# A change to a kernel

A Trainium2 kernel in raw Bass. Each change is traced through the code before it is run; then its result is given, and at the end why.

## The inputs

From the reference program:

~~~python
kernel_name = 'mk_audio_tower_d4_tok_aud1d256_r4_574c9d'
~~~

The reference program's inputs, by name, type and shape:

~~~text
x: float32 [64, 4000]
L0_attn_Wq: float32 [64, 64]
L0_attn_bq: float32 [64]
L0_attn_Wk: float32 [64, 64]
L0_attn_bk: float32 [64]
L0_attn_Wv: float32 [64, 64]
L0_attn_bv: float32 [64]
L0_attn_Wo: float32 [64, 64]
L0_attn_bo: float32 [64]
L0_ffn_Wr: float32 [64, 8]
L0_ffn_br: float32 [8]
L0_ffn_W1: float32 [8, 64, 128]
L0_ffn_b1: float32 [8, 128]
L0_ffn_W2: float32 [8, 128, 64]
L0_ffn_b2: float32 [8, 64]
L0_ffn_gamma: float32 [64]
L0_ffn_beta: float32 [64]
L1_attn_W_Q: float32 [64, 64]
L1_attn_W_K: float32 [64, 64]
L1_attn_W_V: float32 [64, 64]
L1_ffn_ln1_w: float32 [64]
L1_ffn_ln2_w: float32 [64]
L1_ffn_wq: float32 [64, 64]
L1_ffn_wk: float32 [32, 64]
L1_ffn_wv: float32 [32, 64]
L1_ffn_wo: float32 [64, 64]
L1_ffn_router_w: float32 [8, 64]
L1_ffn_w1: float32 [8, 170, 64]
L1_ffn_w2: float32 [8, 64, 170]
L1_ffn_w3: float32 [8, 170, 64]
L2_attn_W_embed: float32 [3, 192, 64]
L2_attn_b_embed: float32 [3, 192]
L2_attn_W_out: float32 [64, 192]
L2_attn_b_out: float32 [64]
L2_ffn_attention_mask: float32 [8, 1, 1, 1024]
L2_ffn_wr: float32 [64, 1]
L2_ffn_br: float32 [1]
L2_ffn_w1: float32 [64, 256]
L2_ffn_b1: float32 [256]
L2_ffn_w2: float32 [256, 64]
L2_ffn_b2: float32 [64]
L3_attn_Wqkv: float32 [64, 1536]
L3_attn_Wout: float32 [512, 64]
L3_attn_bout: float32 [64]
L3_ffn_gate_w: float32 [64, 8]
L3_ffn_gate_b: float32 [8]
L3_ffn_w1: float32 [8, 64, 256]
L3_ffn_b1: float32 [8, 256]
L3_ffn_w2: float32 [8, 256, 64]
L3_ffn_b2: float32 [8, 64]
~~~

## The kernel

This version passes the check below. Parts that the changes do not touch are left out, as marked.

~~~python
import math
from contextlib import ExitStack
import numpy as np
import concourse.bass as bass
from concourse import mybir
F32 = mybir.dt.float32
BF16 = mybir.dt.bfloat16
ALU = mybir.AluOpType
ACT = mybir.ActivationFunctionType
AX = mybir.AxisListType
BATCH, SAMPLES = 64, 4000
C = 64
POINTS = 4 * (SAMPLES - 1) + 1
T = (POINTS - 64) // 64 + 1
PT = 125
OFF = T - PT
ROWS = (OFF, PT)
PAIRS = BATCH // 2
EXPERTS = 8
NEG = -1.0e30
# ... lines 21 to 26 stand in the diff
    "att0.loaded": 2,
    "att0.m_done": 2,
    "att0.max_ready": 8,
    "att0.mean_stored": 2,
    "att0.qm_ready": 2,
    "att0.s_done": 8,
# ... lines 33 to 44 left out
    "att1.s_done": 8,
    "att1.st_done": 8,
    "att1.stored": 2,
    "att1.vec": 4,
    "att2.const_loaded": 5,
# ... lines 50 to 67 stand in the diff
    "att3.scaled": 16,
    "att3.stored": 2,
    "att3.v0_ready": 2,
    "att3.v1_ready": 2,
    "att3.v_done": 2,
# ... lines 73 to 121 left out
class Event:
# ... lines 123 to 126 left out
        self.per = PER.get(self.key, 1)
# ... lines 128 to 130 left out
    def one(self):
        self.fired += 1
        return self.sem, self.unit
    def after(self, i, k=None):
        k = self.per - 1 if k is None else k
        return self.sem, (i * self.per + (self.per + k + 2)) * self.unit
    def before(self, i):
        return self.sem, (i * self.per + (self.per + 1)) * self.unit
    def lagging(self, i):
        return self.sem, (i * self.per + 1) * self.unit
    def latest(self, i):
        return self.after(i, (self.fired - 1) % self.per)
# ... lines 143 to 146 left out
        self.per = PER.get(self.key, 1)
        self.fired = 0
    def one(self, u):
        self.fired += 1
        return self.sems[u], 16
    def after(self, n, u):
        return self.sems[u], (n - u) * (8 * self.per) + 16 * self.per + self.start
    def lagging(self, n, u):
        return self.sems[u], (n - u) * (8 * self.per) + 16
class Stage:
# ... lines 157 to 162 left out
    def __exit__(self, *e):
# ... lines 164 to 168 left out
        sems = [x for s in self.events.values() for x in (s.sems if isinstance(s, TransferEvents) else [s.sem])]
# ... lines 170 to 172 left out
    def event(self, name, dma=False, bodies=1):
        s = self.events[name] = Event(self.nc, self.name, name, 16 if dma else 1)
        s.loops = bodies
        return s
    def transfers(self, name, bodies=BODIES, start=16):
# ... lines 178 to 180 left out
    def sb(self, name, shape, dt=F32):
        return self.ctx.enter_context(self.nc.sbuf_tensor(f"{self.name}_{name}", shape, dt))
    def held(self, engine):
        gate = self.gates.get(engine.engine)
        if gate is None:
            gate = self.gates[engine.engine] = self.nc.alloc_semaphore(
                name=f"{self.name}_held_{len(self.gates)}")
        engine.sem_inc(gate, 1)
# ... lines 189 to 204 left out
def load_pair(sp, tile, dram, i, width=C):
# ... lines 206 to 209 left out
def store_pair(sp, dram, tile, i, width=C):
# ... lines 211 to 214 left out
class Norm:
    def __init__(self, st, rows, groups, bodies=1, name="norm"):
# ... lines 217 to 222 left out
        self.expo = st.sb(name + "_exponent", [rows, groups])
# ... lines 224 to 227 left out
    def center(self, v, i, x, chain):
        v.reduce_sum(self.sum[:, :], x, AX.X).then_inc(*chain.one())
        v.wait_ge(*chain.latest(i))
        v.tensor_scalar(self.sum[:, :], self.sum[:, :], -1.0 / C, None, ALU.mult).then_inc(*chain.one())
        v.wait_ge(*chain.latest(i))
        v.tensor_tensor(self.xc[:, :, :], x, bc(self.sum[:, :], C), ALU.add).then_inc(*self.centered.one())
    def scale(self, v, i, k, x, out, eps, chain):
# ... lines 235 to 252 left out
def stage_tokenizer(nc, A, h):
# ... lines 254 to 262 left out
    with Stage(nc, "tok") as st:
# ... lines 264 to 276 left out
        bias = st.sb("bias", [128, 4])
        pI = st.psum("pI", [128, 2, 512])
        pM = st.psum("pM", [128, 2, 512])
        const_loaded = st.event("const_loaded", dma=True)
# ... lines 281 to 295 left out
        with st.block() as block:
# ... lines 297 to 353 left out
            def _(a):
                a.wait_ge(*memset_done.after(0))
                for s in range(SLOTS):
                    if s < GROUPS:
# ... lines 358 to 364 left out
                        a.activation(gauss[:, u, :], gauss[:, u, :], ACT.Exp, bias=bias[:, 2:3],
                                     scale=-0.5).then_inc(*kernels_done.one())
# ... lines 367 to 439 left out
def pipelined(engine, front, main, steps=None):
# ... lines 441 to 448 left out
class HalfNorm:
    def __init__(self, st, bodies, name="norm", rows=PT, groups=4, ways=1, about=True):
# ... lines 451 to 457 left out
        self.expo = st.sb(name + "_exponent", shape)
# ... lines 459 to 496 left out
    def scale(self, g, n, out, way=0):
# ... lines 498 to 500 left out
def waves(engine, parts, steps, period=2):
# ... lines 502 to 517 left out
def since(n, first):
    return not isinstance(n, int) or n >= first
def upto(n):
    return min(n, PAIRS - 1) if isinstance(n, int) else n
def streamed(sp, ahead, keep, store, lead=4):
# ... lines 523 to 539 left out
    def __init__(self, st, twice=False, tiles=2, rows=PT):
        self.st, self.twice = st, twice
        self.tiles = tiles
# ... lines 543 to 545 left out
        self.xT = st.sb("xT", [C + 1, 2, 2, T])
        self.H1 = st.sb("H1", [rows, 2, tiles, 2, C])
        self.ident = st.sb("ident", [128, 128])
        self.norm = Norm(st, rows, 2 * tiles, bodies=BODIES)
        self.pX = st.psum("pX", [C * (1 + twice), 2, 256])
        self.const_loaded = st.event("const_loaded", dma=True)
# ... lines 552 to 557 left out
        self.xT_ready = st.event("xT_ready", bodies=BODIES)
        self.h_ready = st.event("h_ready", bodies=BODIES)
# ... lines 560 to 563 left out
    def stream(self, sp, src, dst, beside=None, after=None):
# ... lines 565 to 611 left out
    def transpose(self, pe, n, u):
        pe.wait_ge(*self.xn_ready.after(n))
        pe.wait_ge(*self.xT_ready.before(n))
        self.st.held(pe)
        transpose_rows(pe, self.pX, self.xn[:, u, :, :, :], self.ident).then_inc(*self.xT_done.one())
# ... lines 617 to 621 left out
        ins = self.norm.scale(v, n, 0, self.norm.xc[:, :, :], g4(self.xn[:, u, :, :, 0:C]), 1e-5, self.front_vec)
# ... lines 623 to 635 left out
def const(sp, signal, dst, src):
    sp.dma_start(dst, src).then_inc(*signal.one())
# ... lines 638 to 647 left out
        self.earlier = st.sb("rank_earlier", [rows, EXPERTS * EXPERTS])
# ... lines 649 to 664 left out
def stage_attention0(nc, A, h, mean_dram):
    H, D = 4, 16
    DV = D + 1
    ROOM = 128 // H
    STEPS = 8
    WAVES = 8
    with Stage(nc, "att0") as st:
        norm = HalfNorm(st, bodies=WAVES)
# ... lines 673 to 677 left out
        ident = st.sb("ident", [128, 128])
        ident16 = st.sb("ident16", [128, 128], BF16)
# ... lines 680 to 682 left out
        wo = st.sb("wo", [2 * C, 2 * C])
        bqk = st.sb("bqk", [128, 2])
        bv = st.sb("bv", [PT, 2 * H * DV])
        bo = st.sb("bo", [PT, C])
        xT = st.sb("xT", [2 * C, 2, T])
        qT = st.sb("qT", [128, 2, 2, T])
        kT = st.sb("kT", [128, 2, 2, T])
        qmT = st.sb("qmT", [128, 2, T])
        V = st.sb("V", [PT, 2, 2, 2 * H, 32])
# ... lines 692 to 696 left out
        oT = st.sb("oT", [2 * C, T])
        mean = st.sb("mean", [2 * C, 2 * PAIRS])
        pX = st.psum("pX", [128, 512])
        pQ = st.psum("pQ", [128, 2, 512])
        pS = st.psum("pS", [PT, 4, 512])
        pO = st.psum("pO", [128, 512])
        const_loaded = st.event("const_loaded", dma=True)
# ... lines 704 to 1007 left out
        ident = st.sb("ident", [128, 128])
# ... lines 1009 to 1027 left out
        const_loaded = st.event("const_loaded", dma=True)
# ... lines 1029 to 1131 left out
def stage_ffn0(nc, A, h, extra, gates, chosen):
    E, F = EXPERTS, 128
    STEPS, PERIOD, WAVES = 4, 8, 16
    with Stage(nc, "ffn0") as st:
        norm = HalfNorm(st, bodies=WAVES)
# ... lines 1137 to 1139 left out
        ident = st.sb("ident", [128, 128])
# ... lines 1141 to 1145 left out
        xT = st.sb("xT", [2 * C, T])
        hT = st.sb("hT", [F, 2, 2, T])
        yT = st.sb("yT", [2 * C, T])
# ... lines 1149 to 1154 left out
        scaled = st.sb("scaled", [PT, 4, C])
# ... lines 1156 to 1160 left out
        const_loaded = st.event("const_loaded", dma=True)
        memset_done = st.event("memset_done")
        loaded = st.transfers("loaded", bodies=WAVES)
        weights = st.transfers("weights", bodies=WAVES)
# ... lines 1165 to 1389 left out
LOW = T + PT
def stage_retention1(nc, A, h):
    STEPS, WAVES, ROUNDS = 4, 4, 6
    with Stage(nc, "ret1") as st:
        norm = HalfNorm(st, bodies=WAVES)
# ... lines 1395 to 1398 left out
        ident = st.sb("ident", [128, 128])
# ... lines 1400 to 1402 left out
        xT = st.sb("xT", [2 * C, T])
        turn = st.sb("turn", [2 * C, 2, 2, T])
        qkT = st.sb("qkT", [2 * C, 2, T])
        V = st.sb("V", [PT, 2, 2, 2, C])
# ... lines 1407 to 1411 left out
        pO = st.psum("pO", [PT, 512])
        const_loaded = st.event("const_loaded", dma=True)
# ... lines 1414 to 1569 left out
def stage_attention1(nc, A, h, hx_dram, flatT_dram, mix_dram):
    H, D, KV = 4, 16, 2
# ... lines 1572 to 1574 left out
    STEPS, PERIOD, WAVES = 8, 4, 12
    with Stage(nc, "att1") as st:
        norm = HalfNorm(st, bodies=WAVES, ways=2)
# ... lines 1578 to 1583 left out
        ident = st.sb("ident", [128, 128])
        ident16 = st.sb("ident16", [128, 128], BF16)
        mask = st.sb("mask", [PT, 2, LOW])
        mask16 = st.sb("mask16", [PT, 2, LOW], BF16)
        wqk = st.sb("wqk", [2 * C, 4, 128])
        wv = st.sb("wv", [2 * C, 2 * KV * D])
        wo = st.sb("wo", [2 * C, 2 * C])
# ... lines 1591 to 1594 left out
        xT = st.sb("xT", [2 * C, 2, T])
        turn = st.sb("turn", [128, 2, 2, 2, T])
        qT = st.sb("qT", [128, 2, 2, T])
        kT = st.sb("kT", [128, PERIOD, 2, T])
        qmT = st.sb("qmT", [128, 2, T])
        V = st.sb("V", [PT, 2, 2, 2 * KV, 32])
# ... lines 1601 to 1604 left out
        of = st.sb("of", [PT, 4 * H, D])
        oT = st.sb("oT", [2 * C, T])
# ... lines 1607 to 1619 left out
        pQ = st.psum("pQ", [128, 2, 512])
        pS = st.psum("pS", [PT, 4, 512])
        pO = st.psum("pO", [128, 512])
        const_loaded = st.event("const_loaded", dma=True)
# ... lines 1624 to 2091 left out
        self.st = st
# ... lines 2093 to 2097 left out
    def split(self, e, n, u, x):
        top, low = slice(0, C), slice(C, 2 * C)
        hm, hl, rest = (y.rearrange("c (b t) -> c b t", b=2) for y in (self.hm[:, u, :], self.hl[:, u, :],
                                                                       self.rest[:, :]))
        def link(ins):
            ins.then_inc(*self.chain.one())
            e.wait_ge(*self.chain.latest(n))
            self.st.held(e)
        e.wait_ge(*self.ready.before(n))
        self.st.held(e)
        link(e.tensor_copy(hl, x))
        link(e.tensor_tensor(rest, x, hl, ALU.subtract))
        link(e.tensor_copy(hm[top], hl[top]))
        link(e.tensor_copy(hm[low], rest[low]))
        link(e.tensor_tensor(rest[low], rest[low], hm[low], ALU.subtract))
        e.tensor_copy(hl[low], rest[low]).then_inc(*self.ready.one())
# ... lines 2114 to 2126 left out
        ident = st.sb("ident", [128, 128])
# ... lines 2128 to 2131 left out
        yT = st.sb("yT", [2 * C, T])
# ... lines 2133 to 2135 left out
        const_loaded = st.event("const_loaded", dma=True)
# ... lines 2137 to 2143 left out
        y_done = st.event("y_done", bodies=BODIES)
        yT_ready = st.event("yT_ready", bodies=BODIES)
        turned = st.event("turned", bodies=BODIES)
        h_ready = st.event("h_ready", bodies=BODIES)
# ... lines 2148 to 2227 left out
                    def outputs(first):
                        if first == 0:
                            pe.wait_ge(*yT_ready.before(n))
                        pe.wait_ge(*hid_ready.after(n))
                        st.held(pe)
                        for k in range(first, first + NCH // 2):
                            for b in range(2):
                                ins = pe.matmul(pY[b * C:(b + 1) * C, 0:T], w2[:, k, :], hT[:, u, k, b, :],
                                                start=(k == 0), stop=(k == NCH - 1))
                        if first:
                            ins.then_inc(*y_done.one())
# ... lines 2239 to 2282 left out
def stage_attention2(nc, A, h):
    TH, HEADS, W = T // 3, 3, 192
    WC = W // 2
    SCALE = C ** -0.5
    STEPS, WAVES = 4, 6
    GR = 2 * HEADS
    EVEN = TH // 16 * 16
    with Stage(nc, "att2") as st:
        norm = HalfNorm(st, bodies=WAVES, rows=TH, groups=GR)
# ... lines 2292 to 2295 left out
        ident = st.sb("ident", [128, 128])
        we = st.sb("we", [WC, HEADS, 2, C])
        be = st.sb("be", [WC, HEADS, 2])
        wo = st.sb("wo", [WC, 2, C])
        bo = st.sb("bo", [TH, C])
# ... lines 2301 to 2303 left out
        bias = st.sb("bias", [TH, HEADS, 2, C])
        xT = st.sb("xT", [2 * C, 2, T])
        AT = st.sb("AT", [2 * C, 2, HEADS, TH])
        V = st.sb("V", [TH, 2, 2, HEADS * C])
# ... lines 2308 to 2310 left out
        PTr = st.sb("PTr", [TH, GR * TH])
# ... lines 2312 to 2318 left out
        pP = st.psum("pP", [TH, 512])
        pO = st.psum("pO", [TH, 512])
        const_loaded = st.event("const_loaded", dma=True)
        memset_done = st.event("memset_done")
        folded = st.event("folded")
        weights = st.event("weights")
# ... lines 2325 to 2339 left out
        with st.block() as block:
# ... lines 2341 to 2417 left out
            def _(pe):
                pe.wait_ge(*const_loaded.after(0))
                for hd in range(HEADS):
                    for b in range(2):
                        r = slice(b * C, (b + 1) * C)
                        at = slice(hd * C, (hd + 1) * C)
# ... lines 2424 to 2477 left out
                def ends(n, u, step):
# ... lines 2479 to 2485 left out
                    if step == 2:
# ... lines 2487 to 2490 left out
                        for b in range(2):
                            for hd in range(HEADS):
                                g = b * HEADS + hd
                                at = (2 * hd + b) * C
# ... lines 2495 to 2499 left out
            def _(a):
# ... lines 2501 to 2510 left out
                def soft(n, u, step):
                    if step == 1:
# ... lines 2513 to 2516 left out
                        for b in range(2):
                            for hd in range(HEADS):
                                g = b * HEADS + hd
                                ins = a.activation(P[:, u, g, :], pS[:, b, hd * TH:(hd + 1) * TH], ACT.Exp,
                                                   bias=nb[:, g:g + 1], accum_out=den[:, u, hd, b:b + 1])
# ... lines 2522 to 2575 left out
def stage_depths2(nc, A, h):
    F, KEEP = 256, int(0.5 * T) - 1
    STEPS, WAVES, ROUNDS = 4, 4, 6
    with Stage(nc, "mod2") as st:
        norm = HalfNorm(st, bodies=WAVES)
# ... lines 2581 to 2584 left out
        ident = st.sb("ident", [128, 128])
# ... lines 2586 to 2592 left out
        xT = st.sb("xT", [2 * C, T])
# ... lines 2594 to 2599 left out
        yT = st.sb("yT", [2 * C, T])
# ... lines 2601 to 2608 left out
        const_loaded = st.event("const_loaded", dma=True)
# ... lines 2610 to 2618 left out
        with st.block() as block:
# ... lines 2620 to 2651 left out
            def _(g):
                g.wait_ge(*memset_done.after(0))
                def pre(n, u, step):
# ... lines 2655 to 2660 left out
                    if step == 3:
# ... lines 2662 to 2664 left out
                        norm.scale(g, n, g4(xn[:, u, :, :, :])).then_inc(*xn_ready.one())
# ... lines 2666 to 2681 left out
            def _(pe):
# ... lines 2683 to 2709 left out
                def main(n, u, step):
# ... lines 2711 to 2720 left out
                    if step == 1:
                        pe.wait_ge(*hid_ready.after(n))
                        pe.wait_ge(*yT_ready.before(n))
# ... lines 2724 to 2728 left out
                        ins.then_inc(*y_done.one())
                    if step == 2:
                        pe.wait_ge(*yT_ready.after(n))
# ... lines 2732 to 2735 left out
                        ins.then_inc(*turned.one())
                waves(pe, (lambda n, u, step: None, proj, main), STEPS)
            @block.scalar
            def _(a):
                a.wait_ge(*const_loaded.after(0))
                def proj(n, u, step):
                    if step == 0:
                        a.wait_ge(*xT_done.after(n))
                        a.wait_ge(*hid_done.before(n))
                        a.activation(xT[:, :], pX[:, 0:T], ACT.Copy).then_inc(*xT_ready.one())
                    if step == 1:
# ... lines 2747 to 2750 left out
                        a.activation(W[:, u, :, :], pW[:, :, 0:T], ACT.Identity, bias=br[:, 0:1]).then_inc(
                            *w_ready.one())
                        a.wait_ge(*hid_done.after(n))
                        if since(n, 2):
                            a.wait_ge(*y_done.after(n - 2))
                        for k in range(2):
                            ins = a.activation(hT[:, u, k, :, :], pH[:, :, k * T:(k + 1) * T], ACT.Gelu_apprx_tanh,
                                               bias=b1[:, k:k + 1])
                        ins.then_inc(*hid_ready.one())
                def main(n, u, step):
                    if step == 1:
                        a.wait_ge(*y_done.after(n))
                        a.wait_ge(*turned.before(n))
                        a.activation(yT[:, :], pY[:, 0:T], ACT.Identity, bias=b2[:, 0:1]).then_inc(*yT_ready.one())
                waves(a, (lambda n, u, step: None, proj, main), STEPS)
            @block.vector
            def _(v):
                v.memset(norm.expo[:, :], -0.5).then_inc(*memset_done.one())
# ... lines 2769 to 2776 left out
                def main(n, u, step):
# ... lines 2778 to 2792 left out
                    if step == 3:
# ... lines 2794 to 2799 left out
                        v.wait_ge(*turned.after(n))
# ... lines 2801 to 2804 left out
def stage_attention3(nc, A, h):
    H, D, KNN = 8, 64, 32
    HP = H // 2
    STEPS, PLACES = 2 * HP, 6
    WAVES = 6
    SCALE = D ** -0.5
    TAKEN = -3.0e38
    with Stage(nc, "att3") as st:
        norm = HalfNorm(st, bodies=WAVES)
        F = st.sb("F", [PT, 2, 2, 2, C])
        X = st.sb("X", [PT, 2, 2, 2, C])
        xn = st.sb("xn", [PT, 2, 2, C])
# ... lines 2817 to 2824 stand in the diff
        xT = st.sb("xT", [2 * C, 2, T])
        sqT = st.sb("sqT", [2 * C, T])
        near = st.sb("near", [PT, 2, 2, T])
# ... lines 2828 to 2870 stand in the diff
                    st.held(sp)
                    for ins in load_pair(sp, F[:, u, :, :, :], h, n):
# ... lines 2873 to 2887 left out
            def _(g):
                g.wait_ge(*memset_done.after(0))
                def pre(n, u, x):
                    s, place = divmod(x, PLACES)
                    if place == 5:
# ... lines 2893 to 2899 left out
                        if s == 5:
                            g.wait_ge(*xT_done.before(n))
                            norm.scale(g, n, g4(xn[:, :, :, :])).then_inc(*xn_ready.one())
                    if s == 7 and place == 1:
                        g.wait_ge(*xT_ready.after(n))
                        g.wait_ge(*d_done.before(n))
                        g.tensor_tensor(sqT[:, :], xT[:, u, :], xT[:, u, :], ALU.mult).then_inc(*sq_ready.one())
                def scale(n, j, c):
                    own = P[:, j % 2, c, :, :]
                    g.wait_ge(*rden_ready.after(n, 2 * j + c))
                    g.tensor_tensor(own, own, bc(rden[:, j % 2, c, :], T), ALU.mult).then_inc(*scaled.one())
                def main(n, u, x):
                    s, place = divmod(x, PLACES)
                    if place in (0, 3) and s >= 1:
                        scale(n, s - 1, place // 3)
                def post(n, u, x):
                    s, place = divmod(x, PLACES)
                    if place in (0, 3) and s == 0:
                        scale(n, STEPS - 1, place // 3)
                waves(g, (pre, nothing, main, post), STEPS * PLACES)
# ... lines 2920 to 2933 stand in the diff
                                               xn[0:ROWS[t], t, :, :].rearrange("p b c -> p (b c)"),
                                               ident[0:ROWS[t], 0:ROWS[t]])
# ... lines 2936 to 2942 stand in the diff
                                r = slice(b * C, (b + 1) * C)
                                pe.matmul(pQ[0:PT, b, t * T:(t + 1) * T], xT[r, u, t * OFF:t * OFF + PT], xT[r, u, :],
                                          start=True, stop=False)
                            for b in range(2):
                                r = slice(b * C, (b + 1) * C)
                                ins = pe.matmul(pQ[0:PT, b, t * T:(t + 1) * T], half[r, :], sqT[r, :], start=False,
                                                stop=True)
# ... lines 2950 to 2973 stand in the diff
                        pe.wait_ge(*qk_ready.after(n, s))
# ... lines 2975 to 2989 stand in the diff
                        pe.matmul(pS[:, 2 * (s % 2) + c, 0:2 * T], ident16[0:PT, 0:PT],
                                  mask16[:, u, b, :, :].rearrange("p t n -> p (t n)"), start=True, stop=True)
                    for t in range(2):
# ... lines 2993 to 2999 stand in the diff
                def turn(n, j, c):
                    pe.wait_ge(*scaled.after(n, 2 * j + c))
                    pe.wait_ge(*pt_ready.after(n, 2 * j + c - 1))
                    st.held(pe)
                    for t in range(2):
                        for kt in range(2):
                            ins = pe.transpose(pP[0:PT, kt * T + t * OFF:kt * T + t * OFF + ROWS[t]],
                                               P[0:ROWS[t], j % 2, c, t, kt * OFF:kt * OFF + PT],
                                               ident[0:ROWS[t], 0:ROWS[t]])
                    ins.then_inc(*pt_done.one())
# ... lines 3010 to 3016 stand in the diff
                    st.held(pe)
# ... lines 3018 to 3027 stand in the diff
                    if place == 1:
                        scores(n, u, s)
# ... lines 3030 to 3033 left out
                def post(n, u, x):
                    s, place = divmod(x, PLACES)
                    if place in (0, 3) and s < 2:
# ... lines 3037 to 3064 stand in the diff
                        a.wait_ge(*xT_done.after(n))
# ... lines 3066 to 3075 stand in the diff
                        a.wait_ge(*v_done.after(n, s - 2))
                        a.activation(V[:, u, s - 2, 0, :], pQ[0:PT, 0, :], ACT.Copy).then_inc(*v0_ready.one())
                def exps(n, j, c):
                    r = j % 2
                    a.wait_ge(*max_ready.after(n, 2 * j + c))
                    a.wait_ge(*pt_done.after(n, 2 * (j - 2) + c))
                    for t in range(2):
                        ins = a.activation(P[:, r, c, t, :], pS[:, 2 * r + c, t * T:(t + 1) * T], ACT.Exp,
                                           bias=nb[:, r, c, t:t + 1], accum_out=den[:, r, c, t:t + 1])
                    ins.then_inc(*exp_ready.one())
                def evict(n, j, c):
# ... lines 3087 to 3115 stand in the diff
                        return
                    if s == 0:
                        v.wait_ge(*loaded.after(n, u))
# ... lines 3119 to 3139 left out
                def proj(n, u, x):
# ... lines 3141 to 3143 left out
                    if place == 5 and s in (2, 3):
                        if since(n, 2):
                            v.wait_ge(*o_done.after(n - 2))
                        v.wait_ge(*v_done.after(n, s - 2))
                        v.tensor_copy(V[:, u, s - 2, 1, :], pQ[0:PT, 1, :]).then_inc(*v1_ready.one())
                    if place == 5 and s == 7:
                        if since(n, 2):
                            v.wait_ge(*s_done.after(n - 2))
# ... lines 3152 to 3154 left out
                def invert(n, j, c):
                    r = j % 2
                    v.wait_ge(*exp_ready.after(n, 2 * j + c))
                    v.wait_ge(*scaled.after(n, 2 * (j - 2) + c))
                    v.reciprocal(rden[:, r, c, :], den[:, r, c, :]).then_inc(*rden_ready.one())
                def main(n, u, x):
                    s, place = divmod(x, PLACES)
                    if place in (2, 3):
                        c = place - 2
                        v.wait_ge(*s_done.after(n, 2 * s + c))
                        v.wait_ge(*exp_ready.after(n, 2 * (s - 2) + c))
                        v.tensor_reduce(nb[:, s % 2, c, :], pS[:, 2 * (s % 2) + c, 0:2 * T].rearrange(
# ... lines 3167 to 3183 stand in the diff
                        v.wait_ge(*stored.lagging(n, u))
                        v.tensor_tensor(H1[:, u, :, :, :].rearrange("p t b c -> p (t b c)"), pQ[0:PT, 1, 0:256],
                                        X[:, u, :, :, :].rearrange("p t b c -> p (t b c)"), ALU.add).then_inc(
                            *h_ready.one())
                waves(v, (pre, proj, main, post), STEPS * PLACES)
def stage_switch3(nc, A, h, mix_dram, out):
# ... lines 3190 to 3193 left out
    STEPS, PLACES, PERIOD = E, 5, 4
    WAVES, ROUNDS = 8, 12
    with Stage(nc, "sw3") as st:
        norm = HalfNorm(st, bodies=WAVES)
# ... lines 3198 to 3201 left out
        ident = st.sb("ident", [128, 128])
# ... lines 3203 to 3208 left out
        one = st.sb("one", [1, PT])
        first = st.sb("first", [PT, E])
        upto_f = st.sb("upto", [PT, PT])
# ... lines 3212 to 3214 left out
        xT = st.sb("xT", [2 * C, PERIOD, T])
# ... lines 3216 to 3234 left out
        const_loaded = st.event("const_loaded", dma=True)
# ... lines 3236 to 3249 left out
        with st.block() as block:
# ... lines 3251 to 3322 left out
            def _(g):
                g.wait_ge(*memset_done.after(0))
                def pre(n, u, x):
                    s, place = divmod(x, PLACES)
                    if place == 3:
# ... lines 3328 to 3334 left out
                        if s == 6:
                            g.wait_ge(*xT_done.before(n))
                            norm.scale(g, n, g4(xn[:, :, :, :])).then_inc(*xn_ready.one())
# ... lines 3338 to 3352 left out
            def _(pe):
                pe.wait_ge(*const_loaded.after(0))
                pe.wait_ge(*memset_done.after(0))
                def gate(n, u, x):
# ... lines 3357 to 3368 left out
                    if s == 1:
                        pe.wait_ge(*xT_ready.after(n))
                        st.held(pe)
                        for t in range(2):
                            at = slice(t * 2 * E, (t + 1) * 2 * E)
# ... lines 3374 to 3376 left out
                    if s == 4:
# ... lines 3378 to 3385 left out
                        both, b0, b1 = slice(0, 2 * E), slice(0, E), slice(E, 2 * E)
# ... lines 3387 to 3406 left out
                def outputs(n, e):
                    pe.wait_ge(*hid_ready.after(n, 2 * e + 1))
                    pe.wait_ge(*z_ready.after(n, e - 2))
                    st.held(pe)
                    for k in (2 * e, 2 * e + 1):
                        for b in range(2):
                            ins = pe.matmul(pY[b * C:(b + 1) * C, e % 2, 0:T], w2[:, k, :], hT[:, k % 4, b, :],
                                            start=(k % 2 == 0), stop=(k % 2 == 1))
                    ins.then_inc(*y_done.one())
# ... lines 3416 to 3470 left out
            def _(v):
# ... lines 3472 to 3542 left out
                def post(n, u, x):
# ... lines 3544 to 3563 left out
                    if place == 4 and s == 4:
                        v.wait_ge(*turned.after(n))
# ... lines 3566 to 3594 left out
def interpolation_taps():
# ... lines 3596 to 3611 left out
    both = np.zeros((36, (T + 1) // 2, 2, 64), f)
# ... lines 3613 to 3671 left out
def kernel(**inputs):
# ... lines 3673 to 3677 left out
    given = {k: _np.asarray(v) for k, v in inputs.items()}
    x = given.pop("x")
    arrays = dict(constants())
    turned = _np.concatenate([x[:, :1], x[:, :1], x], axis=1).T
    arrays["x_turned"] = _np.concatenate([turned, _np.zeros_like(turned[0:2])], axis=0)
    for name, a in given.items():
# ... lines 3684 to 3687 left out
        if name == "L0_ffn_W1":
            each = _np.concatenate([_np.concatenate([a, a], axis=1), given["L0_ffn_W2"]], axis=2)
            both = _np.zeros((8, 8, 128, 384), _np.float32)
# ... lines 3691 to 3702 left out
        if name == "L2_ffn_wr":
            arrays["wr_wide"] = _np.broadcast_to(a, (64, PT))
        if name == "L2_ffn_br":
            arrays["mod2_br"] = a.reshape(1)
        if name == "L2_ffn_b1":
            arrays["mod2_b1"] = a.reshape(2, 128).T
# ... lines 3709 to 3715 stand in the diff
    arrays["att0_wv"] = diagonal(per_head(given["L0_attn_Wv"].T, 4, 17))
    arrays["att0_wo"] = diagonal(given["L0_attn_Wo"].T)
    arrays["att0_bqk"] = _np.stack([per_head(given["L0_attn_bq"], 4), per_head(given["L0_attn_bk"], 4, 32, 1.0)], 1)
    arrays["att0_bv"] = _np.tile(per_head(given["L0_attn_bv"], 4, 17, 1.0), 2)
# ... lines 3720 to 3724 left out
            wide.append(twice(per_head(rows.reshape(64, 64).T, 4)))
    arrays["att1_wqk"] = _np.concatenate(wide, 1)
    arrays["att1_wv"] = diagonal(given["L1_ffn_wv"].T)
# ... lines 3728 to 3733 stand in the diff
        turns += [given[name], given[name].reshape(64, 32, 2)[:, :, ::-1].reshape(64, 64)]
    arrays["ret1_w"] = _np.concatenate([diagonal(a) for a in turns + [given["L1_attn_W_V"]]], 1)
    arrays["sw3_wg"] = diagonal(given["L3_ffn_gate_w"])
    arrays["sw3_bg"] = _np.tile(given["L3_ffn_gate_b"], 2)
    arrays["sw3_b2"] = twice(given["L3_ffn_b2"].T)
    arrays["att1_ones"] = (_np.arange(128) % 32 == 16).astype(_np.float32)[:, None]
    arrays = {f"in_{k}": _np.ascontiguousarray(a) for k, a in arrays.items()}
    A = {k[3:]: nc.dram_tensor(k, a.shape, _mybir.dt.from_np(a.dtype), kind="ExternalInput").ap()
         for k, a in arrays.items()}
# ... lines 3743 to 3746 left out
~~~

## The check

Each version is built for the chip and then run in the instruction-level simulator with its race detector on. The run must end, and the outputs must be finite and agree with the reference within bounds. A version can fail by a data race, a semaphore race, a deadlock, NaN or inf, wrong values, a read of memory that it has not written, or a refusal by the build. The simulator fills memory that was never written with NaN and refuses most reads of bytes that still belong to an earlier tile.

## Change 1, to the kernel above

~~~diff
--- before.py
+++ after.py
@@ -21,6 +21,10 @@
 BODIES = 4
 TRANSPOSED = ("L2_attn_W_out",)
 PER = {
+    "att3.const_loaded": 5,
+    "att3.yT_ready": 2,
+    "att3.qk_ready": 5,
+    "att3.qk_done": 5,
     "att0.const_loaded": 8,
     "att0.exp_ready": 8,
     "att0.kept": 2,
@@ -50,18 +54,14 @@
     "att2.kept": 6,
     "att2.loaded": 6,
     "att2.stored": 6,
-    "att3.const_loaded": 7,
     "att3.exp_ready": 16,
     "att3.kept": 2,
     "att3.loaded": 2,
     "att3.max_ready": 16,
     "att3.near_ready": 2,
-    "att3.oT_ready": 8,
     "att3.o_done": 8,
     "att3.pt_done": 16,
     "att3.pt_ready": 16,
-    "att3.qk_done": 8,
-    "att3.qk_ready": 8,
     "att3.rden_ready": 16,
     "att3.rounds": 16,
     "att3.s_done": 16,
@@ -2817,8 +2817,12 @@
         H1 = st.sb("H1", [PT, 2, 2, 2, C])
         ident = st.sb("ident", [128, 128])
         ident16 = st.sb("ident16", [128, 128], BF16)
-        w = st.sb("w", [2 * C, 3 * H * D])
+        wT = st.sb("wT", [128, 3, HP, C])
         wo = st.sb("wo", [128, HP, C])
+        wqk = st.sb("wqk", [2 * C, H * C])
+        wvo = st.sb("wvo", [2 * C, H * C])
+        both = st.sb("both", [2 * C, 2 * C])
+        fold = st.sb("fold", [2 * C, C])
         bo = st.sb("bo", [2 * C, 1])
         diag = st.sb("diag", [PT, 2, T])
         half = st.sb("half", [2 * C, PT])
@@ -2828,43 +2832,43 @@
         top8 = st.sb("top8", [PT, 2, 2, 8])
         mask16 = st.sb("mask16", [PT, 2, 2, 2, T], BF16)
         qT = st.sb("qT", [128, 2, HP, 2, T])
-        kT = st.sb("kT", [128, 2, HP, 2, T])
+        kT = st.sb("kT", [128, 2, 2, T])
         V = st.sb("V", [PT, 2, 2, 2, H * D])
         nb = st.sb("nb", [PT, 2, 2, 2])
         P = st.sb("P", [PT, 2, 2, 2, T])
         den = st.sb("den", [PT, 2, 2, 2])
         rden = st.sb("rden", [PT, 2, 2, 2])
         PTr = st.sb("PTr", [PT, 2, 2, 2 * T])
-        oT = st.sb("oT", [128, 2, HP, 2, T])
-        yT = st.sb("yT", [2 * C, T])
+        yT = st.sb("yT", [2 * C, 2, T])
         pQ = st.psum("pQ", [128, 2, 512])
         pS = st.psum("pS", [PT, 4, 512])
         pP = st.psum("pP", [128, 512])
         pO = st.psum("pO", [128, 512])
         const_loaded = st.event("const_loaded", dma=True)
         memset_done = st.event("memset_done")
+        folded = st.event("folded")
+        weights = st.event("weights")
         loaded = st.transfers("loaded", bodies=WAVES)
         kept = st.transfers("kept", bodies=WAVES)
         stored = st.transfers("stored", bodies=WAVES)
         names = """xn_ready xT_done xT_ready sq_ready d_done near_ready rounds mask_ready qk_done qk_ready v_done
-            v0_ready v1_ready s_done max_ready exp_ready rden_ready scaled pt_done pt_ready o_done oT_ready y_done
-            yT_ready turned h_ready"""
+            v0_ready v1_ready s_done max_ready exp_ready rden_ready scaled pt_done pt_ready o_done yT_ready turned
+            h_ready"""
         (xn_ready, xT_done, xT_ready, sq_ready, d_done, near_ready, rounds, mask_ready, qk_done, qk_ready, v_done,
-         v0_ready, v1_ready, s_done, max_ready, exp_ready, rden_ready, scaled, pt_done, pt_ready, o_done, oT_ready,
-         y_done, yT_ready, turned, h_ready) = (st.event(x, bodies=WAVES) for x in names.split())
+         v0_ready, v1_ready, s_done, max_ready, exp_ready, rden_ready, scaled, pt_done, pt_ready, o_done, yT_ready,
+         turned, h_ready) = (st.event(x, bodies=WAVES) for x in names.split())
         def nothing(n, u, x):
             pass
-        def latest(event, n, k):
-            return event.after(n, k) if not isinstance(n, int) or n < PAIRS else event.after(PAIRS - 1)
+        def latest(event, n):
+            return event.after(upto(n))
         with st.block() as block:
             @block.sync
             def _(sp):
                 cl = const_loaded
                 const(sp, cl, ident[:, :], A["const_ident"])
-                for b in range(2):
-                    const(sp, cl, w[b * C:(b + 1) * C, :], A["L3_attn_Wqkv"])
-                    const(sp, cl, bo[b * C:(b + 1) * C, :], A["L3_attn_bout"].rearrange("(c o) -> c o", o=1))
                 const(sp, cl, wo[:, :, :], A["L3_attn_Wout"].rearrange("(k n) c -> n k c", k=HP))
+                const(sp, cl, wT[:, :, :, :], A["att3_WT"].rearrange("(p k n) c -> n p k c", p=3, k=HP))
+                const(sp, cl, bo[0:C, :], A["L3_attn_bout"].rearrange("(c o) -> c o", o=1))
                 const(sp, cl, diag[:, :, :], A["const_self"])
                 def ahead(n, u):
                     sp.wait_ge(*norm.centered.lagging(n))
@@ -2920,14 +2924,26 @@
             @block.tensor
             def _(pe):
                 pe.wait_ge(*const_loaded.after(0))
+                for hp in range(HP):
+                    at = slice(hp * C, (hp + 1) * C)
+                    for b in range(2):
+                        o = slice(b * C, (b + 1) * C)
+                        for c in range(2):
+                            r = slice(c * D, (c + 1) * D)
+                            pe.matmul(pQ[o, c, at], wT[r, 0, hp, :], wT[r, 1, hp, :], start=True, stop=True)
+                        for c, bank in ((0, pP), (1, pO)):
+                            r = slice(c * D, (c + 1) * D)
+                            ins = pe.matmul(bank[o, at], wT[r, 2, hp, :], wo[r, hp, :], start=True, stop=True)
+                ins.then_inc(*folded.one())
                 pe.wait_ge(*memset_done.after(0))
+                pe.wait_ge(*weights.after(0))
                 def pre(n, u, x):
                     s, place = divmod(x, PLACES)
                     if place != 5:
                         return
                     if s == 6:
                         pe.wait_ge(*xn_ready.after(n))
-                        pe.wait_ge(*qk_ready.after(n - 1, 6))
+                        pe.wait_ge(*qk_ready.after(n - 1))
                         st.held(pe)
                         for t in range(2):
                             ins = pe.transpose(pQ[:, 0, t * OFF:t * OFF + ROWS[t]],
@@ -2936,7 +2952,8 @@
                         ins.then_inc(*xT_done.one())
                     if s == 7:
                         pe.wait_ge(*sq_ready.after(n))
-                        pe.wait_ge(*qk_ready.after(n - 1, 7))
+                        if since(n, 3):
+                            pe.wait_ge(*h_ready.after(n - 3))
                         st.held(pe)
                         for t in range(2):
                             for b in range(2):
@@ -2950,24 +2967,19 @@
                         ins.then_inc(*d_done.one())
                 def proj(n, u, x):
                     s, place = divmod(x, PLACES)
-                    if place == 2:
+                    if place == 2 and s < 5:
                         if s == 0:
                             pe.wait_ge(*near_ready.after(n))
-                        elif s in (3, 4):
+                        elif s >= 3:
                             pe.wait_ge(*v0_ready.after(n, s - 3))
                             pe.wait_ge(*v1_ready.after(n, s - 3))
-                        elif s == 5 and since(n, 2):
-                            pe.wait_ge(*yT_ready.after(n - 2))
-                        elif s == 6 and since(n, 2):
-                            pe.wait_ge(*h_ready.after(n - 2))
-                        elif s == 7:
-                            pe.wait_ge(*latest(xT_ready, n + 1, 0))
-                        pe.wait_ge(*qk_ready.after(n, s - 1))
-                        st.held(pe)
-                        at = (s % 2) * H * D + (s // 2) * 128
+                        if s:
+                            pe.wait_ge(*qk_ready.after(n, s - 1))
+                        st.held(pe)
                         for b in range(2):
                             r = slice(b * C, (b + 1) * C)
-                            ins = pe.matmul(pQ[:, b, 0:T], w[r, at:at + 128], xT[r, u, :], start=True, stop=True)
+                            ins = pe.matmul(pQ[:, b, 0:T], wqk[r, s * 128:(s + 1) * 128] if s < HP else both[r, :],
+                                            xT[r, u, :], start=True, stop=True)
                         ins.then_inc(*qk_done.one())
                     if place == 5 and s in (2, 3):
                         t = s - 2
@@ -2975,15 +2987,14 @@
                         st.held(pe)
                         for b in range(2):
                             r = slice(b * C, (b + 1) * C)
-                            ins = pe.matmul(pQ[0:PT, b, :], xT[r, u, t * OFF:t * OFF + PT], w[r, 2 * H * D:3 * H * D],
+                            ins = pe.matmul(pQ[0:PT, b, :], xT[r, u, t * OFF:t * OFF + PT], wvo[r, :],
                                             start=True, stop=True)
                         ins.then_inc(*v_done.one())
                 def scores(n, u, s):
                     b, hp = divmod(s, HP)
                     if s == 0:
                         pe.wait_ge(*mask_ready.after(n))
-                    if s < HP:
-                        pe.wait_ge(*qk_ready.after(n, 2 * hp + 1))
+                        pe.wait_ge(*qk_ready.after(n))
                     pe.wait_ge(*exp_ready.after(n, 2 * (s - 2) + 1))
                     st.held(pe)
                     for c in range(2):
@@ -2993,7 +3004,7 @@
                         for c in range(2):
                             r = slice(c * D, (c + 1) * D)
                             ins = pe.matmul(pS[:, 2 * (s % 2) + c, t * T:(t + 1) * T],
-                                            qT[r, u, hp, b, t * OFF:t * OFF + PT], kT[r, u, hp, b, :], start=False,
+                                            qT[r, u, hp, b, t * OFF:t * OFF + PT], kT[r, u, b, :], start=False,
                                             stop=True, tile_position=(c * D, 0), skip_group_check=True)
                             if t:
                                 ins.then_inc(*s_done.one())
@@ -3010,7 +3021,8 @@
                 def values(n, u, j):
                     b, hp = divmod(j, HP)
                     pe.wait_ge(*pt_ready.after(n, 2 * j + 1))
-                    pe.wait_ge(*oT_ready.after(n, j - 1))
+                    if hp == 0:
+                        pe.wait_ge(*yT_ready.after(n - 1, b))
                     if j == 0:
                         pe.wait_ge(*v0_ready.after(n))
                         pe.wait_ge(*v1_ready.after(n))
@@ -3018,10 +3030,10 @@
                     for kt in range(2):
                         for c in range(2):
                             hd = 2 * hp + c
-                            ins = pe.matmul(pO[c * D:(c + 1) * D, 0:T],
-                                            V[0:ROWS[kt], u, kt, b, hd * D:(hd + 1) * D],
-                                            PTr[0:ROWS[kt], j % 2, c, kt * T:(kt + 1) * T], start=(kt == 0),
-                                            stop=(kt == 1))
+                            ins = pe.matmul(pO[c * C:(c + 1) * C, b * T:(b + 1) * T],
+                                            V[0:ROWS[kt], u, kt, b, hd * C:(hd + 1) * C],
+                                            PTr[0:ROWS[kt], j % 2, c, kt * T:(kt + 1) * T],
+                                            start=(j % HP == 0 and kt == 0), stop=(hp == HP - 1 and kt == 1))
                     ins.then_inc(*o_done.one())
                 def main(n, u, x):
                     s, place = divmod(x, PLACES)
@@ -3037,28 +3049,20 @@
                         turn(n, s + STEPS - 2, place // 3)
                     if place == 4 and s < 3:
                         values(n, u, s + STEPS - 3)
-                    if place == 5 and s == 4:
-                        pe.wait_ge(*oT_ready.after(n))
-                        pe.wait_ge(*latest(qk_ready, n + 2, 4))
-                        pe.wait_ge(*h_ready.before(n))
-                        st.held(pe)
-                        for hp in range(HP):
-                            for b in range(2):
-                                ins = pe.matmul(pQ[b * C:(b + 1) * C, 0, 0:T], wo[:, hp, :], oT[:, u, hp, b, :],
-                                                start=(hp == 0), stop=(hp == HP - 1))
-                        ins.then_inc(*y_done.one())
                     if place == 5 and s == 5:
                         pe.wait_ge(*yT_ready.after(n))
-                        pe.wait_ge(*latest(qk_ready, n + 2, 5))
+                        pe.wait_ge(*latest(qk_ready, n + 2))
                         st.held(pe)
                         for t in range(2):
-                            ins = pe.transpose(pQ[0:PT, 1, t * 128:(t + 1) * 128], yT[:, t * OFF:t * OFF + PT],
-                                               ident[:, :])
+                            for b in range(2):
+                                ins = pe.matmul(pQ[0:PT, 1, t * 128 + b * C:t * 128 + (b + 1) * C],
+                                                yT[:, b, t * OFF:t * OFF + PT], fold[:, :], start=True, stop=True)
                         ins.then_inc(*turned.one())
                 waves(pe, (pre, proj, main, post), STEPS * PLACES)
             @block.scalar
             def _(a):
                 a.wait_ge(*const_loaded.after(0))
+                a.wait_ge(*weights.after(0))
                 def pre(n, u, x):
                     s, place = divmod(x, PLACES)
                     if place == 5 and s == 6:
@@ -3066,10 +3070,10 @@
                         a.activation(xT[:, u, :], pQ[:, 0, 0:T], ACT.Copy).then_inc(*xT_ready.one())
                 def proj(n, u, x):
                     s, place = divmod(x, PLACES)
-                    if place == 3:
+                    if place == 3 and s < 5:
                         a.wait_ge(*qk_done.after(n, s))
-                        a.activation((kT if s % 2 else qT)[:, u, s // 2, :, :], pQ[:, :, 0:T], ACT.Copy,
-                                     scale=1.0 if s % 2 else SCALE).then_inc(*qk_ready.one())
+                        a.activation(qT[:, u, s, :, :] if s < HP else kT[:, u, :, :], pQ[:, :, 0:T],
+                                     ACT.Copy).then_inc(*qk_ready.one())
                     if place == 5 and s in (2, 3):
                         if since(n, 2):
                             a.wait_ge(*o_done.after(n - 2))
@@ -3087,29 +3091,50 @@
                     a.wait_ge(*pt_done.after(n, 2 * j + c))
                     a.wait_ge(*o_done.after(n, j - 2))
                     a.activation(PTr[:, j % 2, c, :], pP[0:PT, 0:2 * T], ACT.Copy).then_inc(*pt_ready.one())
+                def outputs(n, b):
+                    a.wait_ge(*o_done.after(n, (b + 1) * HP - 1))
+                    a.wait_ge(*turned.before(n))
+                    a.activation(yT[:, b, :], pO[:, b * T:(b + 1) * T], ACT.Identity, bias=bo[:, 0:1]).then_inc(
+                        *yT_ready.one())
                 def main(n, u, x):
                     s, place = divmod(x, PLACES)
                     if place in (0, 2) and s >= 1:
                         exps(n, s - 1, place // 2)
                     if place in (1, 4) and s >= 2:
                         evict(n, s - 2, place // 4)
+                    if place == 5 and s == 6:
+                        outputs(n, 0)
                 def post(n, u, x):
                     s, place = divmod(x, PLACES)
                     if place in (0, 2) and s == 0:
                         exps(n, STEPS - 1, place // 2)
                     if place in (1, 4) and s < 2:
                         evict(n, s + STEPS - 2, place // 4)
-                    if place == 5 and s == 4:
-                        a.wait_ge(*y_done.after(n))
-                        a.activation(yT[:, :], pQ[:, 0, 0:T], ACT.Identity, bias=bo[:, 0:1]).then_inc(*yT_ready.one())
+                    if place == 5 and s == 2:
+                        outputs(n, 1)
                 waves(a, (pre, proj, main, post), STEPS * PLACES)
             @block.vector
             def _(v):
                 v.memset(half[:, :], -0.5)
-                v.memset(norm.expo[:, :], -0.5)
+                v.memset(bo[C:2 * C, :], 0.0)
+                v.memset(norm.expo[:, :], -0.5).then_inc(*memset_done.one())
+                v.wait_ge(*memset_done.after(0))
                 v.wait_ge(*const_loaded.after(0))
-                v.tensor_copy(ident16[:, :], ident[:, :]).then_inc(*memset_done.one())
-                v.wait_ge(*memset_done.after(0))
+                v.tensor_copy(ident16[:, :], ident[:, :])
+                for b in range(2):
+                    r = slice(b * C, (b + 1) * C)
+                    v.tensor_copy(fold[r, :], ident[r, r])
+                    for c in range(2):
+                        v.tensor_copy(both[r, c * C:(c + 1) * C], ident[r, r])
+                v.wait_ge(*folded.after(0))
+                for c, bank in ((0, pP), (1, pO)):
+                    at = slice(c * C, (c + 1) * C)
+                    v.tensor_scalar(wqk[:, :].rearrange("p (k n) -> p k n", k=HP)[:, :, at],
+                                    pQ[:, c, 0:HP * C].rearrange("p (k n) -> p k n", k=HP), SCALE, None, ALU.mult)
+                    ins = v.tensor_copy(wvo[:, :].rearrange("p (k n) -> p k n", k=HP)[:, :, at],
+                                        bank[:, 0:HP * C].rearrange("p (k n) -> p k n", k=HP))
+                ins.then_inc(*weights.one())
+                v.wait_ge(*weights.after(0))
                 def pre(n, u, x):
                     s, place = divmod(x, PLACES)
                     if place != 5:
@@ -3167,17 +3192,10 @@
                             "p (t n) -> p t n", t=2), AX.X, ALU.max, negate=True).then_inc(*max_ready.one())
                     if place in (0, 3) and s >= 1:
                         invert(n, s - 1, place // 3)
-                    if place == 5 and s >= 3:
-                        keep_values(n, u, s - 3)
-                def keep_values(n, u, j):
-                    v.wait_ge(*o_done.after(n, j))
-                    v.tensor_copy(oT[:, u, j % HP, j // HP, :], pO[:, 0:T]).then_inc(*oT_ready.one())
                 def post(n, u, x):
                     s, place = divmod(x, PLACES)
                     if place in (0, 3) and s == 0:
                         invert(n, STEPS - 1, place // 3)
-                    if place == 5 and s < 3:
-                        keep_values(n, u, s + STEPS - 3)
                     if place == 0 and s == 6:
                         v.wait_ge(*turned.after(n))
                         v.wait_ge(*kept.after(n, u))
@@ -3709,7 +3727,7 @@
         if name == "L2_ffn_b2":
             arrays["mod2_b2"] = twice(a[:, None])
     for name in ("L1_attn_W_Q", "L1_attn_W_K", "L1_attn_W_V", "L1_ffn_wq", "L1_ffn_wk", "L1_ffn_wv", "L1_ffn_wo", "L1_ffn_router_w", "L1_ffn_ln1_w", "L1_ffn_ln2_w", "L0_attn_Wq", "L0_attn_Wk", "L0_attn_Wv", "L0_attn_Wo", "L0_attn_bq", "L0_attn_bk", "L0_attn_bv", "L0_ffn_W1", "L0_ffn_W2", "L0_ffn_b1", "L1_ffn_w1", "L1_ffn_w2", "L1_ffn_w3", "L2_attn_b_embed", "L2_ffn_attention_mask",
-                 "L2_ffn_wr", "L2_ffn_br", "L2_ffn_b1", "L2_ffn_b2", "L3_ffn_w1", "L3_ffn_b1", "L3_ffn_b2", "L3_ffn_gate_w", "L3_ffn_gate_b"):
+                 "L2_ffn_wr", "L2_ffn_br", "L2_ffn_b1", "L2_ffn_b2", "L3_attn_Wqkv", "L3_ffn_w1", "L3_ffn_b1", "L3_ffn_b2", "L3_ffn_gate_w", "L3_ffn_gate_b"):
         del arrays[name]
     arrays["att0_wq"] = twice(per_head(given["L0_attn_Wq"].T, 4))
     arrays["att0_wk"] = twice(per_head(given["L0_attn_Wk"].T, 4))
@@ -3728,6 +3746,7 @@
     arrays["att1_wo"] = diagonal(given["L1_ffn_wo"].T)
     arrays["att1_wr"] = diagonal(given["L1_ffn_router_w"].T)
     arrays["att1_ln"] = _np.stack([_np.tile(given["L1_ffn_ln1_w"], 2), _np.tile(given["L1_ffn_ln2_w"], 2)], 1)
+    arrays["att3_WT"] = given["L3_attn_Wqkv"].T
     arrays["att2_be"] = given["L2_attn_b_embed"].reshape(6, 96).T
     turns = []
     for name in ("L1_attn_W_Q", "L1_attn_W_K"):
~~~

### Trace

1. Hunks in order.
 - PER: const_loaded 7→5, qk_ready/qk_done 8→5, yT_ready 1→2, oT_ready dropped.
 - Buffers: w, oT dropped; wT, wqk, wvo, both, fold added; kT loses its HP axis; yT gains a batch axis.
 - Events: folded and weights added; y_done and oT_ready removed; `latest` loses its k argument.
 - Loads: ident, wo, wT, bo[0:C], diag.
 - PE: folding matmuls into pQ, pP, pO; new waits in pre; proj cut to five steps; scores, values and the final turn rewritten.
 - Scalar: five evictions, and `outputs` reads pO.
 - Vector: setup copies; keep_values gone.
 - Host: att3_WT added, L3_attn_Wqkv deleted.

2. Constants. Five `const` calls are printed and PER says 5. wT is `"(p k n) c -> n p k c"` with 3·4·128 = 1536 rows, the columns of Wqkv transposed. The bo top half comes by DMA, the bottom half by `v.memset(bo[C:2*C, :], 0.0)`; these are disjoint partitions. Scalar reads bo after const_loaded and `weights`, and the memset stands before `memset_done`, which Vector itself waits for. All 128 rows are written.

3. Folding algebra. pQ[cin, c, hp·64+ck] = Σ_d Wq·Wk for head 2hp+c. The copy into wqk viewed `(k n)` with n=128, at c·64, gives column hp·128+c·64+ck. `wqk[r, s*128:(s+1)*128]` then yields qT rows (c, ck). `both` is two identities side by side, so kT carries xT in both 64-row halves, and the score contracts over ck. SCALE is applied once, in wqk. wvo column (2hp+c)·64+cout matches `hd * C`. The algebra agrees.

4. Do folding matmuls from different row tiles share a bank? Row tile c·64 goes to pQ bank c; for V, c=0 goes to pP and c=1 to pO. Each bank sees one row tile, so the row-tile collision of the Trainium skill's PSUM page does not arise. Vector reads after `folded`, on the last of these in-order matmuls; PE reuses the banks after `weights`.

5. ident16, fold, both and wqk are written on Vector before the instruction that carries `weights`, and wvo's last copy is that instruction. PE waits for it before the loop. half is written before the expo memset that carries memset_done, which PE waits for too.

6. pQ through one wave, with pre n, proj n-1, main n-2, post n-3 (from `latest(qk_ready, n + 2)` in post).
 - proj s=0 waits near_ready; s=1..4 wait qk_ready(s-1); s=3,4 also wait v0/v1 of s-3.
 - V at s=2,3 waits qk_ready(n, s), indices 2 and 3 of 5.
 - post s=5 writes bank 1 after all five qk_ready; V's second eviction was awaited at s=4.
 - pre s=6 writes bank 0 after qk_ready(n-1), last.
 - pre s=7 writes both banks: sq_ready implies xT was evicted from bank 0, and `h_ready.after(n - 3)` says Vector finished bank 1. For n=0,1,2 no post has run.
 The removed steps 5 to 7 of proj took their waits with them, but their writes are gone too. At the tail, `upto` caps n+2 at 31.

7. Event starts. With per=5, before(0)=6 and after(-1, 4)= -5+5+4+2 = 6, so the first transpose passes. With per=2, yT_ready.after(-1,0)=2 and after(-1,1)=3 against a start of 3, so both pass.

8. pO accumulation. T=249, so b=0 uses columns 0–248 and b=1 uses 249–497, below 512. `start` is true at j=0 and j=4, kt=0. For c=0 it clears bits on quadrants 0–1, for c=1 on 2–3. At j=4 the bits of b=0 fall, but its group stopped at j=3 and the data stay. Eight matmuls (4 hp × 2 kt) per half sum correctly, in PE order.

9. Can values(n,4) write the pO bank while `outputs(n, 0)` reads columns of b=0? Its own wait, `yT_ready.after(n - 1, 1)`, does not cover that read. Scalar order: evict(4,1) at s=6 place 4, outputs(n,0) at s=6 place 5, then evict(5,0) at s=7 place 1. PE reaches values(n,4) at s=7 place 4, after turn(n,5,1) at place 3, which has `pe.wait_ge(*pt_ready.after(n, 2 * j + c - 1))` = index 10, that is evict(5,0). The skill's PSUM page calls Scalar's queue strict FIFO, and that increment sits on an engine instruction behind the outputs read. The collision is closed by this indirect wait.

10. The same question for values(n+1,0) against outputs(n,1). The read is at scalar s=2 place 5; the write is at PE s=3 place 4, after turn(n+1,1,1) at place 3 waiting index 2, evict(1,0) at scalar s=3 place 1. It is ordered, and the tail has no later write.

11. yT reuse and deadlock. outputs(n,0) waits turned.before(n), so turned(n-1), on PE at s=5 place 5 of the same wave. That needs yT_ready(n-1) last, from scalar s=2, and qk_ready from s=4, all earlier. outputs(n,0) also needs o_done(n,3), PE s=6 place 4, which needs evict(3,1) at s=5. outputs(n,1) needs o_done(n,7), PE s=2 place 4, which needs evict(7,1) at s=1. No cycle appears.

12. qT[:,u] and kT[:,u] of n are written at s=0..4 place 3, after scalar's exps of job 7 of n-2 at place 0, which waits max_ready and thus s_done. scores waits all five qk_ready once at s=0; these come from the previous wave. V still waits o_done.after(n-2).

13. Final turn. lhsT yT[:, b, 125 tokens] by fold[128,64] adds the two halves, bias once, to column t·128+b·64, which is Vector's `p t b c` order. Its four starts touch disjoint columns with no accumulation across them.

14. Space: about 34 KB of w, oT and kT leaves and about 9 KB arrives, so SBUF shrinks. Other uses of `latest` in left-out lines cannot be seen.

15. No fault is met. The riskiest access is the scalar read of half the pO bank beside PE's other half, closed by turn's `pt_ready` wait. The forecast is a pass.

Verdict before the run: it passes the check (chance of passing: 85 in 100).

### Result

The version passed the check. It also gave the right result on a Trainium2 chip.

## Why change 1 passed

A near version failed with a data race:

~~~text
PsumBankConflict: PSUM bank conflict (core 0): PE WRITE(att3_pQ) and the earlier PE WRITE(att3_pQ) both use PSUM bank 0, partitions 0-31, and nothing orders them: the earlier instruction is PE instruction #10667 and engine PE is only synchronized with PE instructions through #10666. PSUM collision: two Tensor Engine matmuls from different row tiles (stationary operands at SBUF partitions 0 and 64, tiling mode 64x64) write the same PSUM bank quadrant (partitions 0-63 and 0-63) without ordering. The PE array runs different row tiles of one tiling mode concurrently; on trn2 this is NRT error 1004 (PSUM_COLLISION) at 4 or more fp32 columns per matmul and silently wrong sums at 1-2 columns.
[cut]
~~~

From that version to this one:

~~~diff
--- before.py
+++ after.py
@@ -2926,11 +2926,13 @@
                 pe.wait_ge(*const_loaded.after(0))
                 for hp in range(HP):
-                    for c in range(2):
-                        r = slice(c * D, (c + 1) * D)
-                        at = slice(hp * 128 + c * C, hp * 128 + (c + 1) * C)
-                        for b in range(2):
-                            o = slice(b * C, (b + 1) * C)
-                            pe.matmul(pQ[o, 0, at], wT[r, 0, hp, :], wT[r, 1, hp, :], start=True, stop=True)
-                            ins = pe.matmul(pQ[o, 1, at], wT[r, 2, hp, :], wo[r, hp, :], start=True, stop=True)
+                    at = slice(hp * C, (hp + 1) * C)
+                    for b in range(2):
+                        o = slice(b * C, (b + 1) * C)
+                        for c in range(2):
+                            r = slice(c * D, (c + 1) * D)
+                            pe.matmul(pQ[o, c, at], wT[r, 0, hp, :], wT[r, 1, hp, :], start=True, stop=True)
+                        for c, bank in ((0, pP), (1, pO)):
+                            r = slice(c * D, (c + 1) * D)
+                            ins = pe.matmul(bank[o, at], wT[r, 2, hp, :], wo[r, hp, :], start=True, stop=True)
                 ins.then_inc(*folded.one())
                 pe.wait_ge(*memset_done.after(0))
@@ -3126,6 +3128,11 @@
                         v.tensor_copy(both[r, c * C:(c + 1) * C], ident[r, r])
                 v.wait_ge(*folded.after(0))
-                v.tensor_scalar(wqk[:, :], pQ[:, 0, :], SCALE, None, ALU.mult)
-                v.tensor_copy(wvo[:, :], pQ[:, 1, :]).then_inc(*weights.one())
+                for c, bank in ((0, pP), (1, pO)):
+                    at = slice(c * C, (c + 1) * C)
+                    v.tensor_scalar(wqk[:, :].rearrange("p (k n) -> p k n", k=HP)[:, :, at],
+                                    pQ[:, c, 0:HP * C].rearrange("p (k n) -> p k n", k=HP), SCALE, None, ALU.mult)
+                    ins = v.tensor_copy(wvo[:, :].rearrange("p (k n) -> p k n", k=HP)[:, :, at],
+                                        bank[:, 0:HP * C].rearrange("p (k n) -> p k n", k=HP))
+                ins.then_inc(*weights.one())
                 v.wait_ge(*weights.after(0))
                 def pre(n, u, x):
~~~

The fold is the weakest place. Its stationary operands `wT[r, 0, hp, :]` and `wT[r, 2, hp, :]` start at partition 0 for c=0 and 64 for c=1, so they are two row tiles, with no wait between them. The rule comes from the message and the Trainium skill's PSUM page: different row tiles of one tiling mode must not write one bank quadrant without ordering.

The passing code gives each row tile its own banks. `pe.matmul(pQ[o, c, at], ...)` puts c=0 in pQ bank 0 and c=1 in pQ bank 1, and `((0, pP), (1, pO))` splits the value products the same way. Vector reads each bank after `v.wait_ge(*folded.after(0))`, and PE reuses the banks only after `pe.wait_ge(*weights.after(0))`.

The near version wrote `pQ[o, 0, at]` for both values of c, and `pQ[o, 1, at]` likewise. Columns were disjoint, but bank and quadrants were not. The message names att3_pQ, bank 0, stationary operands at partitions 0 and 64. That fits the `pQ[o, 0, at]` writes of c=0 and c=1. The output partitions 0-63 mean b=0 for both; the hp of each is not printed.

The other tight place is pO, where values of b=1 share a bank with the read in `outputs(n, 0)`. The `pt_ready` wait in `turn` orders them. This version also gave the right result on the chip; the near version on the chip is not run.

The trace in hindsight. The forecast was right. Step 4 decided it: "Each bank sees one row tile" is what the near version lacked. Steps 9 and 10 closed the pO sharing through index 10 and index 2 of pt_ready; they infer main's `turn` and `values` calls, which are left out, from the calls in post.

Step 12 is false in "exps of job 7 of n-2 at place 0": `exps(n, STEPS - 1, place // 2)` runs c=0 at place 0 and c=1 at place 2. Both precede the place 3 write, so the closure stands. The space totals recount to 34032 bytes out and 8932 in. The doubt of step 14 about left-out uses of `latest` is settled as harmless for this run.

To carry over. When matmuls that use half the partitions as the stationary operand are added, list the start partition and the PSUM bank of each, and check that no two row tiles of one tiling mode write the same bank quadrant without a wait or an explicit drain between them, even at disjoint columns.
